# A change to a kernel

A Trainium2 kernel in raw Bass. Each change is traced through the code before it is run; then its result is given, and at the end why.

## The inputs

From the reference program:

~~~python
kernel_name = 'mk_gnn_preln_d2_gnn_r8_4f386d'
_drawn_inputs = setup_inputs
def setup_inputs(seed: int=0):
    np.random.seed(seed)
    _w = jnp.asarray
    def _rec_inputs():
        import jax
        import jax.numpy as jnp
        _gk = jax.random.key(seed)
        x = -0.0005121 + 1.001 * jax.random.normal(jax.random.fold_in(_gk, 1), (12500, 32), jnp.float32)
        src = jax.random.randint(jax.random.fold_in(_gk, 2), (400000,), 0, 12500, jnp.int32)
        dst = jax.random.randint(jax.random.fold_in(_gk, 3), (400000,), 0, 12500, jnp.int32)
        _o = jnp.argsort(dst, stable=True)
        src = src[_o]
        dst = dst[_o]
        edge_attr_32 = -9.77346e-05 + 0.999888 * jax.random.normal(jax.random.fold_in(_gk, 12), (400000, 32), jnp.float32)
        node_vec1 = jax.random.uniform(jax.random.fold_in(_gk, 13), (12500, 1), jnp.float32, 0.0, 0.999991)
        node_vec1_n2 = jax.random.uniform(jax.random.fold_in(_gk, 14), (12500, 1), jnp.float32, 0.0, 0.999991)
        return (x, src, dst, edge_attr_32, node_vec1, node_vec1_n2)
    x, src, dst, edge_attr_32, node_vec1, node_vec1_n2 = _rec_inputs()
    def _L0_gnn_setup():
        import jax, jax.numpy as jnp
        import numpy as np
        N_NODES = 12500
        N_EDGES = 200000
        D_FEAT = 32
        key = jax.random.key(seed)
        k1, k2, k3, k4, k5 = jax.random.split(key, 5)
        src_feats = jax.random.normal(k1, (N_NODES, D_FEAT), dtype=jnp.float32)
        cj = jax.random.uniform(k2, (N_NODES, 1), dtype=jnp.float32)
        ci = jax.random.uniform(k3, (N_NODES, 1), dtype=jnp.float32)
        src_idx = jax.random.randint(k4, (N_EDGES,), 0, N_NODES, dtype=jnp.int32)
        dst_idx = jax.random.randint(k5, (N_EDGES,), 0, N_NODES, dtype=jnp.int32)
        return {'src_feats': src_feats, 'cj': cj, 'ci': ci, 'src_idx': src_idx, 'dst_idx': dst_idx}
    _L0_gnn_all = _L0_gnn_setup()
    _L0_gnn_in = {k: v for k, v in _L0_gnn_all.items() if k in ()}
    del _L0_gnn_all
    def _L1_gnn_setup():
        import jax, jax.numpy as jnp
        import numpy as np
        N_NODES = 6250
        N_EDGES = 200000
        D_FEAT = 32
        key = jax.random.key(seed)
        k1, k2, k3, k4 = jax.random.split(key, 4)
        node_feat = jax.random.normal(k1, (N_NODES, D_FEAT), dtype=jnp.float32)
        edge_feat = jax.random.normal(k2, (N_EDGES, D_FEAT), dtype=jnp.float32)
        eps = jnp.zeros((1,), dtype=jnp.float32)
        src = jax.random.randint(k3, (N_EDGES,), 0, N_NODES, dtype=jnp.int64)
        dst = jax.random.randint(k4, (N_EDGES,), 0, N_NODES, dtype=jnp.int64)
        return {'node_feat': node_feat, 'edge_feat': edge_feat, 'eps': eps, 'src': src, 'dst': dst}
    _L1_gnn_all = _L1_gnn_setup()
    _L1_gnn_in = {k: v for k, v in _L1_gnn_all.items() if k in ('eps',)}
    del _L1_gnn_all
    return {'x': x, 'src': src, 'dst': dst, 'edge_attr_32': edge_attr_32, 'node_vec1': node_vec1, 'node_vec1_n2': node_vec1_n2, 'L1_gnn_eps': _L1_gnn_in['eps']}
def setup_inputs(seed=0):
    import zlib
    import numpy as np
    out = dict(_drawn_inputs(seed))
    spreads = {}
    factors = {}
    for name, (base, spread) in spreads.items():
        noise = np.random.default_rng([zlib.crc32(name.encode()), seed]).standard_normal(out[name].shape)
        drawn = base * np.exp(spread * noise) if base else spread * noise
        out[name] = jnp.asarray(drawn.astype(out[name].dtype))
    for name, factor in factors.items():
        out[name] = (out[name] * factor).astype(out[name].dtype)
    return out
~~~

## The kernel

This version passes the check below. Parts that the changes do not touch are left out, as marked.

~~~python
import concourse.bass as bass
from concourse import mybir
from contextlib import ExitStack
F32 = mybir.dt.float32
I32 = mybir.dt.int32
F16 = mybir.dt.float16
BF16 = mybir.dt.bfloat16
ALU = mybir.AluOpType
ACT = mybir.ActivationFunctionType
AX = mybir.AxisListType.X
LN_EPS = 1e-5
def gnn_two_layers(nc, x, src, dst, edge_attr, node_vec1, node_vec1_n2, eps, out):
    N, F = x.shape
    E = src.shape[0]
    P = 128
    TILES = 25
    PT = [5, 4]
    PTMAX = max(PT)
    GT = [TILES - n for n in PT]
    SUPER = P * TILES
    NS = E // SUPER
    SLOTS = 2
    assert E == NS * SUPER and NS % SLOTS == 1 and 3 < NS <= P
    WINDOW = 128
    NP = 125
    C = N // NP
    CHUNKS = 4
    CC = C // CHUNKS
    assert N == NP * C and C == CHUNKS * CC
    WINDOWS = -(-N // WINDOW)
    ACC = N + WINDOW
    LAYERS = 2
    S = 3
    J = 5
    G = C // J
    GC = CC // J
    assert C == G * J and CC == GC * J
    WIDE = F * S * J
# ... lines 39 to 47 left out
    def done(s):
        return s + SLOTS + 1
    def freed(s):
        return s + 1
    src_v = src.rearrange("(r j) -> r j", j=TILES)
    attr_v = edge_attr.rearrange("(r j) f -> r (j f)", j=TILES)
    src_pv = src.rearrange("(s p j) -> p s j", p=P, j=TILES)
    dst_pv = dst.rearrange("(s p j) -> p s j", p=P, j=TILES)
# ... lines 56 to 59 left out
    tables = [nc.dram_tensor(f"table{l}", (N, F), F32, kind="Internal").ap() for l in range(LAYERS)]
    tables_v = [t.rearrange("(p c) f -> p c f", c=C) for t in tables]
    ctx = ExitStack()
    with ctx:
        def sb(name, shape, dt=F32):
            return ctx.enter_context(nc.sbuf_tensor(name, shape, dt))
        def pb(name, shape, dt=F32):
            return ctx.enter_context(nc.psum_tensor(name, shape, dt))
        def sem(name):
            return ctx.enter_context(nc.semaphore(name))
        ident = sb("ident", [P, P])
        ident16 = sb("ident16", [P, P], F16)
        join = sb("join", [F * S, F])
        iota_sb = sb("iota_sb", [P, WINDOW])
        window_start = sb("window_start", [P, WINDOWS])
        group_key = sb("group_key", [NP, G])
# ... lines 76 to 86 stand in the diff
        std = sb("std", [NP, C])
        rstd = sb("rstd", [NP, C])
        cj = sb("cj", [NP, C])
        ci = sb("ci", [NP, C])
        parts = sb("parts", [NP, G * WIDE], BF16)
        parts_v = parts[:].rearrange("p (g f s j) -> p g j f s", f=F, s=S, j=J)
        src_key = sb("src_key", [P, NS * PTMAX], F16)
        member = sb("member", [P, NS * PTMAX, J], BF16)
        key = sb("key", [P, NS, TILES])
        dst_all = key[:].bitcast(I32)
        base = sb("base", [P, NS])
        base1 = sb("base1", [P, NS])
        base_i = sb("base_i", [P, NS], I32)
        any_beyond = sb("any_beyond", [P, 1])
        any_beyond_i = sb("any_beyond_i", [P, 1], I32)
# ... lines 102 to 109 stand in the diff
        room = dst_onehot[:].rearrange("p a b c -> p (a b c)").bitcast(F32)
        EDGES = NS * PTMAX
        row_of, col_of, group_of, scaled = (room[:, k * EDGES:(k + 1) * EDGES] for k in range(4))
        room = attr[:].rearrange("p a b c -> p (a b c)")
        src_pe = room[:, 0:EDGES].bitcast(I32).rearrange("p (s t) -> p s t", t=PTMAX)
        room = room[:, EDGES:]
        ends = room[:, 0:2 * NS].rearrange("p (k s) -> p k s", k=2)
        spread = room[0:NS, 2 * NS:2 * NS + 2 * P].rearrange("p (k c) -> p k c", k=2)
        ends_of, span, beyond = (room[0:NS, 2 * NS + 2 * P + k:2 * NS + 2 * P + k + n] for k, n in ((0, 2), (2, 1), (3, 1)))
        acc = sb("acc", [F * S, ACC])
        room = picked[:].bitcast(F32)
        far, far_dst, far_key = (room[:, k * TILES:(k + 1) * TILES] for k in range(3))
        BANK = 512
        candidates = pb("candidates", [P, PTMAX, BANK])
        agg_ps = pb("agg_ps", [P, BANK])
        agg = [agg_ps[0:F * S, k * WINDOW:(k + 1) * WINDOW] for k in range(SLOTS)]
# ... lines 126 to 133 stand in the diff
        def per_layer(name):
            return [sem(f"{name}{l}") for l in range(LAYERS)]
        def per_slot(name):
            return [[sem(f"{name}{l}_{k}") for k in range(SLOTS)] for l in range(LAYERS)]
        x_loaded = [sem(f"x_loaded{k}") for k in range(CHUNKS)]
        small_loaded = sem("small_loaded")
        src_pe_loaded = sem("src_pe_loaded")
        dst_loaded = sem("dst_loaded")
        pool_steps = sem("pool_steps")
        gathers_begun = sem("gathers_begun")
# ... lines 144 to 153 stand in the diff
        ends_turned = sem("ends_turned")
        spread_ready = sem("spread_ready")
        base_spread = sem("base_spread")
        flag_ready = sem("flag_ready")
        loaded = per_slot("loaded")
        gathered = per_slot("gathered")
        key_rows_ready = per_layer("key_rows_ready")
# ... lines 161 to 167 left out
        rows_added = sem("rows_added")
# ... lines 169 to 173 left out
        acc_zeroed = sem("acc_zeroed")
        acc_added = per_layer("acc_added")
        acc_final = sem("acc_final")
        nodes_ready = sem("nodes_ready")
        nodes_used = sem("nodes_used")
        result_ready = sem("result_ready")
        out_stored = sem("out_stored")
# ... lines 181 to 183 left out
        far_added_rows = sem("far_added_rows")
# ... lines 185 to 187 left out
        far_messages = per_layer("far_messages")
        far_key_ready = per_layer("far_key_ready")
        far_onehot = per_layer("far_onehot")
        far_agg = per_layer("far_agg")
        far_added = per_layer("far_added")
# ... lines 193 to 198 stand in the diff
            return bass.ds(s * P, P)
        def over_supertiles(eng, step):
            step(0, 0, 0, 2)
            with eng.Fori(0, (NS - 3) // 2) as i:
                step(2 * i + 1, 1, i, 2)
                step(2 * i + 2, 0, i + 1, 2)
            step(NS - 2, 1, (NS - 3) // 2, 1)
            step(NS - 1, 0, (NS - 1) // 2, 0)
        def spread_beyond(eng):
            eng.wait_ge(flag_ready, 1)
            return eng.value_load(any_beyond_i[0:1, 0:1], min_val=0, max_val=1)
        def summed(l, slot):
            return (rows if l == 0 else attr)[:, slot, :, :].rearrange("p j f -> p (j f)")
        @block.sync
        def _(sp):
            for k in range(CHUNKS):
                sp.dma_start(xs[:, chunk(k), :], x_v[:, chunk(k), :]).then_inc(x_loaded[k], 16)
            sp.dma_start(cj[:], cj_v).then_inc(small_loaded, 16)
# ... lines 217 to 222 stand in the diff
                    sp.dma_start(attr[:, slot, :, :].rearrange("p j f -> p (j f)"),
                                 attr_v[edge_rows(s), :]).then_inc(landed, 16)
            for l in range(LAYERS):
# ... lines 226 to 233 stand in the diff
                    with sp.Fori(0, NS) as s:
                        sp.wait_ge(far_added[l], s * WINDOWS + 1)
                        load(l, s, 0, far_loaded[l])
# ... lines 237 to 242 stand in the diff
            pool.iota(iota_sb[:], pattern=[[1, WINDOW]], base=0, channel_multiplier=0,
                      allow_small_or_imprecise_dtypes=True).then_inc(consts_ready, 1)
            pool.iota(window_start[:], pattern=[[WINDOW, WINDOWS]], base=0, channel_multiplier=0,
                      allow_small_or_imprecise_dtypes=True).then_inc(consts_ready, 1)
            pool.iota(group_key[:], pattern=[[P, G]], base=-MIDDLE * P, channel_multiplier=1,
                      allow_small_or_imprecise_dtypes=True).then_inc(consts_ready, 1)
            pool.iota(less_group_key[:], pattern=[[-P, G]], base=MIDDLE * P, channel_multiplier=-1,
                      allow_small_or_imprecise_dtypes=True).then_inc(consts_ready, 1)
            pool.memset(one[:], 1.0).then_inc(consts_ready, 1)
            pool.wait_ge(pool_steps, 2)
            pool.affine_select(out=ident[:], in_=ident[:], compare_op=ALU.not_equal, fill=1.0, base=0,
                               pattern=[[-1, P]], channel_multiplier=1).then_inc(consts_ready, 1)
            pool.affine_select(out=join[:], in_=join[:], compare_op=ALU.is_ge, fill=0.0, base=0,
                               pattern=[[-S, F]], channel_multiplier=1).then_inc(pool_steps, 1)
            pool.wait_ge(pool_steps, 3)
            pool.affine_select(out=join[:], in_=join[:], compare_op=ALU.is_ge, fill=0.0, base=S - 1,
                               pattern=[[S, F]], channel_multiplier=-1).then_inc(consts_ready, 1)
            def gather(l, slot, tiles, landed):
                pool.sem_inc(gathers_begun, 1)
                for j in range(tiles):
                    pool.indirect_dma_start(
                        rows[:, slot, j, :], None, tables[l],
# ... lines 265 to 273 stand in the diff
                    pool.wait_ge(table_stored[l], 16 * CHUNKS)
                    gather(l, slot, GT[slot], gathered[l][slot])
                over_supertiles(pool, step)
                with pool.If(spread_beyond(pool) > 0):
                    with pool.Fori(0, NS) as s:
                        pool.wait_ge(far_loaded[l], 16 * LOADS[l] * (s + 1))
# ... lines 280 to 287 stand in the diff
                                     scale=1.0 / F).then_inc(std_ready, 1)
            def first_part(l, slot, ready):
                nc.scalar.activation(message[:, slot, :, 0], summed(l, slot),
                                     ACT.Copy if l == 0 else ACT.Relu).then_inc(ready, 1)
# ... lines 292 to 303 stand in the diff
                        groups = range(DVE_GROUPS + b * BATCH, DVE_GROUPS + (b + 1) * BATCH)
                        for g in groups:
                            last = nc.scalar.activation(src_onehot[slot][:, g, :], key_copy[:, 0:PT[slot] * P], ACT.Abs,
                                                        bias=less_group_key[:, g:g + 1])
                        last.then_inc(distance_ready[l], 1)
                        act.wait_ge(distance_ready[l], s * ACT_BATCHES + b + 1)
                        for g in groups:
                            last = nc.scalar.activation(src_onehot[slot][:, g, :], src_onehot[slot][:, g, :], ACT.Relu,
# ... lines 312 to 317 stand in the diff
                            act.wait_ge(candidates_ready[l], s)
                        src_onehots(s + 1, 1 - slot)
                    if l == 0:
                        act.wait_ge(gathered[l][slot], GATHERED[slot] * (use + 1))
                        act.wait_ge(rows_ready[l], s + 1)
# ... lines 323 to 328 left out
                with act.If(spread_beyond(act) > 0):
                    with act.Fori(0, NS) as s:
                        if l == 0:
                            act.wait_ge(far_gathered[l], 16 * TILES * (s + 1))
# ... lines 333 to 335 left out
                        act.wait_ge(far_left[l], s + 1)
                        second_part(l, 0, far_message2[l])
            for k in range(CHUNKS):
                act.wait_ge(result_ready, k + 1)
                act.dma_start(out_v[:, chunk(k), :], xs[:, chunk(k), :]).then_inc(out_stored, 16)
# ... lines 341 to 354 stand in the diff
                                            dst_onehot[:, slot, j, :], start=(j == 0), stop=(j == TILES - 1))
                last.then_inc(finished, 1)
            for l in range(LAYERS):
                def keys(s, slot):
                    for t in range(PT[slot]):
                        column = src_key[:, bass.ds(s * PTMAX + PTMAX - PT[slot] + t, 1)].to_broadcast([P, NP])
                        last = nc.tensor.transpose(key_rows[slot][:, t * P:(t + 1) * P], column, ident16[:])
# ... lines 362 to 367 stand in the diff
                            pe.wait_ge(act_onehot_ready[l], s * ACT_BATCHES + g // BATCH - DVE_BATCHES + 1)
                        for t in range(PT[slot]):
                            last = nc.tensor.matmul(candidates[:, t, 0:WIDE], src_onehot[slot][:, g, t * P:(t + 1) * P],
# ... lines 371 to 381 stand in the diff
                    if left >= 1:
                        pe.wait_ge(picked_ready[l], s + 1)
                        candidate_rows(s + 1, 1 - slot)
                    pe.wait_ge(messages_ready[l], done(s))
                    products(slot, agg[slot], agg_ready[l])
                over_supertiles(pe, step)
                with pe.If(spread_beyond(pe) > 0):
                    with pe.Fori(0, NS) as s:
                        with pe.Fori(0, WINDOWS) as w:
                            pe.wait_ge(far_messages[l], s + 1)
                            pe.wait_ge(far_onehot[l], s * WINDOWS + w + 1)
                            pe.wait_ge(far_added[l], s * WINDOWS + w + 1)
# ... lines 394 to 400 stand in the diff
                                                join[:], start=True, stop=True)
                    last.then_inc(nodes_ready, 1)
        @block.vector
        def _(dve):
            steps = [0]
            def link(ins):
# ... lines 407 to 419 stand in the diff
                if l == 0:
# ... lines 421 to 448 stand in the diff
            link(nc.vector.tensor_copy(iota, iota_sb[:]))
            dve.wait_ge(src_pe_loaded, 16)
            src_flat = src_pe.rearrange("p s t -> p (s t)")
            link(nc.vector.tensor_scalar(scaled, src_flat, 1.0 / C, 0.5 / C - 0.5, ALU.mult, ALU.add))
            link(nc.vector.tensor_scalar(row_of, scaled, ROUND, ROUND, ALU.add, ALU.subtract))
            link(nc.vector.scalar_tensor_tensor(col_of, row_of, -float(C), src_flat, ALU.mult, ALU.add))
            link(nc.vector.tensor_scalar(scaled, col_of, 1.0 / J, 0.5 / J - 0.5, ALU.mult, ALU.add))
            link(nc.vector.tensor_scalar(group_of, scaled, ROUND, ROUND, ALU.add, ALU.subtract))
# ... lines 457 to 484 stand in the diff
                    if not (isinstance(s, int) and s == 0):
                        dve.wait_ge(distance_ready[l], s * ACT_BATCHES)
                    nc.vector.tensor_copy(key_copy[:, 0:PT[slot] * P], key_rows[slot]).then_inc(key_copied[l], 1)
                    for g in range(DVE_GROUPS):
                        one = nc.vector.tensor_scalar(src_onehot[slot][:, g, :], key_rows[slot], group_key[:, g:g + 1],
                                                      None, ALU.is_equal)
                        if g % BATCH == BATCH - 1:
                            one.then_inc(src_onehot_ready[l], 1)
                def dst_onehots(slot, keys):
                    return nc.vector.tensor_tensor(
                        dst_onehot[:, slot, :, :], iota.unsqueeze(1).to_broadcast([P, TILES, WINDOW]),
                        keys.unsqueeze(2).to_broadcast([P, TILES, WINDOW]), ALU.is_equal)
                def add_rows(slot, added):
                    nc.vector.tensor_tensor(attr[:, slot, :, :], attr[:, slot, :, :], rows[:, slot, :, :],
                                            ALU.add).then_inc(added, 1)
                def after_first_part(slot, ready):
                    if l == 0:
                        nc.vector.tensor_tensor(summed(l, slot), summed(l, slot), message[:, slot, :, 0],
                                                ALU.subtract).then_inc(ready, 1)
                    else:
                        nc.vector.scalar_tensor_tensor(summed(l, slot), summed(l, slot), 0.0, message[:, slot, :, 0],
                                                       ALU.max, ALU.subtract).then_inc(ready, 1)
                def third_part(slot, ready):
                    nc.vector.tensor_tensor(message[:, slot, :, 2], summed(l, slot), message[:, slot, :, 1],
                                            ALU.subtract).then_inc(ready, 1)
                def add_window(s, slot):
                    first = dve.value_load(base_i[0:1, bass.ds(s, 1)], min_val=0, max_val=N - 1)
                    dve.wait_ge(agg_ready[l], s + 1)
# ... lines 513 to 524 stand in the diff
                        picked[:, 0:n * WIDE].rearrange("p (t q j) -> p t q j", t=n, j=J),
                        candidates[:, 0:n, 0:WIDE].rearrange("p t (q j) -> p t q j", j=J),
                        member[:, bass.ds(s * PTMAX + PTMAX - n, n), :].unsqueeze(2).to_broadcast([P, n, F * S, J]),
                        ALU.mult).then_inc(picked_ready[l], 1)
                    dve.wait_ge(picked_ready[l], s + 1)
                    nc.vector.reduce_sum(rows[:, slot, GT[slot]:TILES, :], picked[:, 0:n * WIDE].rearrange("p (t f k) -> p t f k", t=n, f=F), AX).then_inc(rows_ready[l], 1)
                    if l == 1:
                        dve.wait_ge(rows_ready[l], s + 1)
# ... lines 533 to 547 stand in the diff
                with dve.If(spread_beyond(dve) > 0):
                    dve.sem_inc(far_added[l], 1)
                    with dve.Fori(0, NS) as s:
                        if l == 0:
                            dve.wait_ge(far_gathered[l], 16 * TILES * (s + 1))
                        else:
                            dve.wait_ge(far_gathered[l], 16 * TILES * (s + 1))
                            add_rows(0, far_added_rows)
                        keys = key[:, bass.ds(s, 1), :].rearrange("p o j -> p (o j)")
                        nc.vector.tensor_scalar(far, keys, float(WINDOW), None, ALU.is_ge).then_inc(far_steps[l], 1)
                        dve.wait_ge(far_steps[l], 2 * s + 1)
                        nc.vector.scalar_tensor_tensor(far_dst, keys, base1[:, bass.ds(s, 1)], far, ALU.add,
                                                       ALU.mult).then_inc(far_steps[l], 1)
# ... lines 561 to 564 left out
                        with dve.Fori(0, WINDOWS) as w:
                            nth = s * WINDOWS + w + 1
                            dve.wait_ge(far_steps[l], 2 * s + 2)
                            nc.vector.tensor_scalar(far_key, far_dst, window_start[:, bass.ds(w, 1)], 1.0,
                                                    ALU.subtract, ALU.subtract).then_inc(far_key_ready[l], 1)
                            dve.wait_ge(far_key_ready[l], nth)
                            dst_onehots(0, far_key).then_inc(far_onehot[l], 1)
                            dve.wait_ge(far_agg[l], nth)
                            dve.wait_ge(far_added[l], nth)
                            window = acc[:, bass.ds(w * WINDOW, WINDOW)]
                            nc.vector.tensor_tensor(window, window, agg[0], ALU.add).then_inc(far_added[l], 1)
                    dve.wait_ge(far_added[l], NS * WINDOWS + 1)
                dve.sem_inc(acc_final, 1)
# ... lines 578 to 603 stand in the diff
    import numpy as np
    import concourse.bacc as bacc
    from concourse.bass_utils import run_bass_kernel_spmd
    nc = bacc.Bacc("TRN2", target_bir_lowering=False, num_devices=1)
    arrays, args = {}, []
    for name in _INS:
# ... lines 610 to 616 left out
~~~

## The check

Each version is built for the chip and then run in the instruction-level simulator with its race detector on. The run must end, and the outputs must be finite and agree with the reference within bounds. A version can fail by a data race, a semaphore race, a deadlock, NaN or inf, wrong values, a read of memory that it has not written, or a refusal by the build. The simulator fills memory that was never written with NaN and refuses most reads of bytes that still belong to an earlier tile. The race detector takes semaphore waits and drains, with what follows from them, as order. Queue order serves between TensorE's matmuls and transposes, except in the row-tile case below; on another engine it does not order a compute instruction's write after an earlier compute instruction's read, whatever the distance. It also counts as data races, when nothing orders them, two engines on one PSUM bank and 32-partition quadrant, reads included; two matmuls from different row tiles of one tiling mode into one bank and quadrant; and two Pool instructions in which different Q7 cores both read or both write the same 16 partitions, the cores being counted from each operand's start partition. A wait on an engine's compute instruction covers its earlier compute instructions. Most reads of SBUF or PSUM bytes last written under another tensor's name are refused, padding included.

## Change 1, to the kernel above

~~~diff
--- before.py
+++ after.py
@@ -76,11 +76,11 @@
         less_group_key = sb("less_group_key", [NP, G])
         one = sb("one", [P, 1])
         ln_eps = sb("ln_eps", [P, 1])
+        zero = sb("zero", [P, 1])
         eps_in = sb("eps_in", [NP, 1])
         eps1 = sb("eps1", [NP, 1])
         xs = sb("xs", [NP, C, F])
         centered = sb("centered", [NP, C, F])
-        squares = sb("squares", [NP, CC, F])
         sums = sb("sums", [NP, C])
         mean = sb("mean", [NP, C])
         sumsq = sb("sumsq", [NP, C])
@@ -102,8 +102,14 @@
         src_i = sb("src_i", [P, SLOTS, TILES], I32)
         rows = sb("rows", [P, SLOTS, TILES, F])
         attr = sb("attr", [P, SLOTS, TILES, F])
-        message = sb("message", [P, SLOTS, TILES * F, S], BF16)
+        message_room = sb("message", [P, SLOTS * TILES * F * S], BF16)
+        message = message_room[:].rearrange("p (a e s) -> p a e s", a=SLOTS, s=S)
         src_onehot = [sb(f"src_onehot{k}", [NP, G, PT[k] * P], BF16) for k in range(SLOTS)]
+        pieces = src_onehot[0][:].rearrange("p g e -> p (g e)").bitcast(F32).rearrange("p (k c f) -> p k c f", c=CC, f=F)
+        product = [pieces[:, k, :, :] for k in range(CHUNKS)]
+        squares = [pieces[:, CHUNKS + k, :, :] for k in range(CHUNKS)]
+        pieces = message_room[0:NP, :].bitcast(F32).rearrange("p (k n) -> p k n", n=CC * F)
+        left_over = [pieces[:, k, :].rearrange("p (g j f) -> p g j f", j=J, f=F) for k in range(3)]
         key_copy = sb("key_copy", [NP, PTMAX * P], F16)
         picked = sb("picked", [P, PTMAX * WIDE], BF16)
         dst_onehot = sb("dst_onehot", [P, SLOTS, TILES, WINDOW], BF16)
@@ -126,8 +132,8 @@
         key_banks = [pb(f"key_rows{k}", [P, 2 * BANK], F16) for k in range(SLOTS)]
         key_rows = [key_banks[k][0:NP, 0:PT[k] * P] for k in range(SLOTS)]
         iota = key_banks[1][:, 2 * (BANK - WINDOW):].bitcast(F32)
-        low_ps, high_ps = candidates[0:NS, 0, 0:P], candidates[0:NS, 1, 0:P]
-        spread_ps = [candidates[:, 2 + k, 0:NS] for k in range(2)]
+        low_ps, high_ps = (agg_ps[0:NS, k * P:(k + 1) * P] for k in range(2))
+        spread_ps = [agg_ps[:, 2 * P + k * NS:2 * P + (k + 1) * NS] for k in range(2)]
         def nodes_in(k):
             pair = candidates[0:NP, 2 * (k % 2):2 * (k % 2) + 2, :].rearrange("p b n -> p (b n)")
             return pair[:, 0:CC * F].rearrange("p (c f) -> p c f", f=F)
@@ -144,10 +150,16 @@
         consts_ready = sem("consts_ready")
         ln_eps_ready = sem("ln_eps_ready")
         dve_steps = sem("dve_steps")
+        product_ready = sem("product_ready")
+        x1_ready = sem("x1_ready")
+        mean_ready = sem("mean_ready")
+        centered_ready = sem("centered_ready")
+        squares_ready = sem("squares_ready")
         var_ready = sem("var_ready")
         std_ready = sem("std_ready")
         table_ready = sem("table_ready")
         table_stored = per_layer("table_stored")
+        part1_ready = sem("part1_ready")
         parts_ready = sem("parts_ready")
         src_key_ready = sem("src_key_ready")
         ends_ready = sem("ends_ready")
@@ -193,6 +205,11 @@
         block = ctx.enter_context(nc.Block())
         def chunk(k):
             return slice(k * CC, (k + 1) * CC)
+        HELPED = CHUNKS - 1
+        def center(eng, k):
+            return eng.tensor_tensor(centered[:, chunk(k), :], xs[:, chunk(k), :], per_node(mean, k), ALU.subtract)
+        def add_product(eng, k):
+            return eng.tensor_tensor(xs[:, chunk(k), :], xs[:, chunk(k), :], product[k], ALU.add)
         def per_node(t, k):
             return t[:, chunk(k)].unsqueeze(2).to_broadcast([NP, CC, F])
         def edge_rows(s):
@@ -217,6 +234,7 @@
             sp.dma_start(ci[:], ci_v).then_inc(small_loaded, 16)
             sp.dma_start(eps_in[:], eps.partition_broadcast(NP)).then_inc(small_loaded, 16)
             sp.dma_start(src_pe, src_pv[:, :, TILES - PTMAX:TILES]).then_inc(src_pe_loaded, 16)
+            sp.dma_start(dst_all, dst_pv).then_inc(dst_loaded, 16)
             def load(l, s, slot, landed):
                 sp.dma_start(src_i[:, slot, :], src_v[edge_rows(s), :]).then_inc(landed, 16)
                 if l == 1:
@@ -226,8 +244,6 @@
                 def step(s, slot, use, left):
                     sp.wait_ge(messages_ready[l], freed(s))
                     load(l, s, slot, loaded[l][slot])
-                    if l == 0 and isinstance(s, int) and s == 0:
-                        sp.dma_start(dst_all, dst_pv).then_inc(dst_loaded, 16)
                 over_supertiles(sp, step)
                 sp.wait_ge(messages_ready[l], done(NS - 1))
                 with sp.If(spread_beyond(sp) > 0):
@@ -237,6 +253,7 @@
                     sp.wait_ge(far_added[l], NS * WINDOWS + 1)
         @block.gpsimd
         def _(pool):
+            pool.memset(zero[:], 0.0).then_inc(ln_eps_ready, 1)
             pool.memset(ln_eps[:], LN_EPS).then_inc(ln_eps_ready, 1)
             pool.memset(ident[:], 0.0).then_inc(pool_steps, 1)
             pool.memset(join[:], 1.0).then_inc(pool_steps, 1)
@@ -265,9 +282,12 @@
                         bass.IndirectOffsetOnAxis(ap=src_i[:, slot, j:j + 1], axis=0),
                     ).then_inc(landed, 16)
             for l in range(LAYERS):
-                if l == 1:
-                    pool.wait_ge(nodes_ready, CHUNKS)
-                pool.memset(acc[:], 0.0).then_inc(acc_zeroed, 1)
+                for k in range(HELPED):
+                    if l == 1:
+                        pool.wait_ge(product_ready, k + 1)
+                        add_product(pool, k).then_inc(x1_ready, 1)
+                    pool.wait_ge(mean_ready, l * HELPED + k + 1)
+                    center(pool, k).then_inc(centered_ready, 1)
                 def step(s, slot, use, left):
                     pool.wait_ge(loaded[l][slot], 16 * LOADS[l] * (use + 1))
                     pool.wait_ge(messages_ready[l], freed(s))
@@ -280,8 +300,15 @@
                         gather(l, 0, TILES, far_gathered[l])
         @block.scalar
         def _(act):
-            act.wait_ge(ln_eps_ready, 1)
+            act.wait_ge(ln_eps_ready, 2)
             act.wait_ge(consts_ready, 7)
+            def square(l, k):
+                act.wait_ge(centered_ready, l * CHUNKS + k + 1)
+                nc.scalar.activation(squares[k], centered[:, chunk(k), :], ACT.Square).then_inc(squares_ready, 1)
+            def table_part1(l, k):
+                for g in range(k * GC, (k + 1) * GC):
+                    last = nc.scalar.activation(parts_v[:, g, :, :, 0], centered[:, g * J:(g + 1) * J, :], ACT.Copy)
+                last.then_inc(part1_ready, 1)
             def deviation(l, k):
                 act.wait_ge(var_ready, l * CHUNKS + k + 1)
                 nc.scalar.activation(std[:, chunk(k)], sumsq[:, chunk(k)], ACT.Sqrt, bias=ln_eps[0:NP, 0:1],
@@ -292,12 +319,14 @@
             def second_part(l, slot, ready):
                 nc.scalar.activation(message[:, slot, :, 1], summed(l, slot), ACT.Copy).then_inc(ready, 1)
             for l in range(LAYERS):
-                deviation(l, 0)
+                square(l, 0)
                 for k in range(CHUNKS):
                     if k + 1 < CHUNKS:
-                        deviation(l, k + 1)
+                        square(l, k + 1)
+                    deviation(l, k)
                     act.wait_ge(table_ready, l * CHUNKS + k + 1)
                     act.dma_start(tables_v[l][:, chunk(k), :], centered[:, chunk(k), :]).then_inc(table_stored[l], 16)
+                    table_part1(l, k)
                 def src_onehots(s, slot):
                     act.wait_ge(key_copied[l], s + 1)
                     for b in range(ACT_BATCHES):
@@ -312,6 +341,9 @@
                                                         bias=one[0:NP, 0:1], scale=-1.0)
                         last.then_inc(act_onehot_ready[l], 1)
                 src_onehots(0, 0)
+                if l == 1:
+                    act.wait_ge(nodes_ready, CHUNKS)
+                nc.scalar.activation(acc[:], zero[0:F * S, 0:1].to_broadcast([F * S, ACC]), ACT.Copy).then_inc(acc_zeroed, 1)
                 def step(s, slot, use, left):
                     if left >= 1:
                         if not (isinstance(s, int) and s == 0):
@@ -341,14 +373,14 @@
             act.wait_ge(out_stored, 16 * CHUNKS)
         @block.tensor
         def _(pe):
-            pe.wait_ge(consts_ready, 7)
-            pe.wait_ge(ends_ready, 2)
-            for k, turned in enumerate((low_ps, high_ps)):
-                nc.tensor.transpose(turned, ends[:, k, :], ident[:]).then_inc(ends_turned, 1)
-            pe.wait_ge(spread_ready, 2)
-            for k in range(2):
-                nc.tensor.matmul(spread_ps[k], spread[:, k, :], ident[0:NS, 0:NS], start=True,
-                                 stop=True).then_inc(base_spread, 1)
+            def search_windows():
+                pe.wait_ge(ends_ready, 2)
+                for k, turned in enumerate((low_ps, high_ps)):
+                    nc.tensor.transpose(turned, ends[:, k, :], ident[:]).then_inc(ends_turned, 1)
+                pe.wait_ge(spread_ready, 2)
+                for k in range(2):
+                    nc.tensor.matmul(spread_ps[k], spread[:, k, :], ident[0:NS, 0:NS], start=True,
+                                     stop=True).then_inc(base_spread, 1)
             def products(slot, out_ps, finished):
                 for j in range(TILES):
                     last = nc.tensor.matmul(out_ps, message[:, slot, j * F:(j + 1) * F, :].rearrange("p f s -> p (f s)"),
@@ -362,6 +394,8 @@
                     last.then_inc(key_rows_ready[l], 1)
                 def candidate_rows(s, slot):
                     for g in range(G):
+                        if isinstance(s, int) and s == 0 and g % GC == 0:
+                            pe.wait_ge(parts_ready, l * CHUNKS + g // GC + 1)
                         if g % BATCH == 0 and g < DVE_GROUPS:
                             pe.wait_ge(src_onehot_ready[l], s * DVE_BATCHES + g // BATCH + 1)
                         elif g % BATCH == 0:
@@ -371,11 +405,13 @@
                                                     parts[:, g * WIDE:(g + 1) * WIDE], start=(g == 0), stop=(g == G - 1))
                     last.then_inc(candidates_ready[l], 1)
                 pe.wait_ge(src_key_ready, 2)
-                pe.wait_ge(nodes_used, 1 if l == 0 else 1 + CHUNKS)
+                if l == 1:
+                    pe.wait_ge(product_ready, CHUNKS)
                 keys(0, 0)
                 keys(1, 1)
-                pe.wait_ge(parts_ready, (l + 1) * CHUNKS)
                 candidate_rows(0, 0)
+                if l == 0:
+                    search_windows()
                 def step(s, slot, use, left):
                     if left == 2:
                         keys(s + 2, slot)
@@ -394,7 +430,8 @@
                             products(0, agg[0], far_agg[l])
                 pe.wait_ge(acc_final, l + 1)
                 for k in range(CHUNKS):
-                    pe.wait_ge(nodes_used, max(1, l * CHUNKS + k))
+                    if k > 1:
+                        pe.wait_ge(product_ready if l == 0 else nodes_used, k - 1)
                     for c in range(CC):
                         node = k * CC + c
                         last = nc.tensor.matmul(nodes_in(k)[:, c, :], acc[:, node:node + C * (NP - 1) + 1:C],
@@ -407,13 +444,17 @@
                 steps[0] += 1
                 ins.then_inc(dve_steps, 1)
                 dve.wait_ge(dve_steps, steps[0])
-            def center(l, k):
+            def mean_of(l, k):
                 link(nc.vector.reduce_sum(sums[:, chunk(k)], xs[:, chunk(k), :], AX))
-                link(nc.vector.tensor_scalar(mean[:, chunk(k)], sums[:, chunk(k)], 1.0 / F, None, ALU.mult))
-                link(nc.vector.tensor_tensor(centered[:, chunk(k), :], xs[:, chunk(k), :], per_node(mean, k), ALU.subtract))
-                link(nc.vector.tensor_tensor(squares[:], centered[:, chunk(k), :], centered[:, chunk(k), :], ALU.mult))
-                nc.vector.reduce_sum(sumsq[:, chunk(k)], squares[:], AX).then_inc(var_ready, 1)
-                dve.wait_ge(var_ready, l * CHUNKS + k + 1)
+                last = nc.vector.tensor_scalar(mean[:, chunk(k)], sums[:, chunk(k)], 1.0 / F, None, ALU.mult)
+                if k < HELPED:
+                    last.then_inc(mean_ready, 1)
+                else:
+                    link(last)
+                    center(nc.vector, k).then_inc(centered_ready, 1)
+            def sum_squares(l, k):
+                dve.wait_ge(squares_ready, l * CHUNKS + k + 1)
+                nc.vector.reduce_sum(sumsq[:, chunk(k)], squares[k], AX).then_inc(var_ready, 1)
             def table_rows(l, k):
                 dve.wait_ge(std_ready, l * CHUNKS + k + 1)
                 link(nc.vector.reciprocal(rstd[:, chunk(k)], std[:, chunk(k)]))
@@ -421,28 +462,28 @@
                     link(nc.vector.tensor_tensor(rstd[:, chunk(k)], rstd[:, chunk(k)], cj[:, chunk(k)], ALU.mult))
                 nc.vector.scalar_tensor_tensor(centered[:, chunk(k), :], centered[:, chunk(k), :], 0.0,
                                                per_node(rstd, k), ALU.max, ALU.mult).then_inc(table_ready, 1)
-            def table_parts(l):
-                dve.wait_ge(table_ready, (l + 1) * CHUNKS)
-                for k in range(CHUNKS):
-                    part = [parts_v[:, k * GC:(k + 1) * GC, :, :, i] for i in range(S)]
-                    whole = centered[:, chunk(k), :].rearrange("p (g j) f -> p g j f", j=J)
-                    left = squares[:].rearrange("p (g j) f -> p g j f", j=J)
-                    link(nc.vector.tensor_copy(part[0], whole))
-                    link(nc.vector.tensor_tensor(left, whole, part[0], ALU.subtract))
-                    link(nc.vector.tensor_copy(part[1], left))
-                    nc.vector.tensor_tensor(part[2], left, part[1], ALU.subtract).then_inc(parts_ready, 1)
-                    dve.wait_ge(parts_ready, l * CHUNKS + k + 1)
+            def table_parts(l, k):
+                dve.wait_ge(table_ready, l * CHUNKS + k + 1)
+                dve.wait_ge(part1_ready, l * CHUNKS + k + 1)
+                part = [parts_v[:, k * GC:(k + 1) * GC, :, :, i] for i in range(S)]
+                whole = centered[:, chunk(k), :].rearrange("p (g j) f -> p g j f", j=J)
+                left = left_over[k % len(left_over)]
+                link(nc.vector.tensor_tensor(left, whole, part[0], ALU.subtract))
+                link(nc.vector.tensor_copy(part[1], left))
+                nc.vector.tensor_tensor(part[2], left, part[1], ALU.subtract).then_inc(parts_ready, 1)
+                dve.wait_ge(parts_ready, l * CHUNKS + k + 1)
             for l in range(LAYERS):
                 dve.sem_inc(messages_ready[l], SLOTS)
-            dve.wait_ge(x_loaded[0], 16)
-            center(0, 0)
-            for k in range(CHUNKS):
-                if k == 0:
-                    dve.wait_ge(small_loaded, 48)
-                if k + 1 < CHUNKS:
-                    dve.wait_ge(x_loaded[k + 1], 16)
-                    center(0, k + 1)
-                table_rows(0, k)
+            for i in range(CHUNKS + 3):
+                if i < CHUNKS:
+                    dve.wait_ge(x_loaded[i], 16)
+                    mean_of(0, i)
+                if 0 <= i - 2 < CHUNKS:
+                    sum_squares(0, i - 2)
+                if 0 <= i - 3 < CHUNKS:
+                    if i == 3:
+                        dve.wait_ge(small_loaded, 48)
+                    table_rows(0, i - 3)
             link(nc.vector.tensor_scalar(eps1[:], eps_in[:], 1.0, None, ALU.add))
             dve.wait_ge(consts_ready, 7)
             nc.vector.tensor_copy(ident16[:], ident[:]).then_inc(src_key_ready, 1)
@@ -457,28 +498,31 @@
             link(nc.vector.scalar_tensor_tensor(col_of, group_of, -float(J), col_of, ALU.mult, ALU.add))
             link(nc.vector.tensor_scalar(group_of, group_of, float(P), -float(MIDDLE * P), ALU.mult, ALU.add))
             nc.vector.tensor_tensor(src_key[:], group_of, row_of, ALU.add).then_inc(src_key_ready, 1)
-            link(nc.vector.tensor_tensor(
-                member[:], iota_sb[:, 0:J].unsqueeze(1).to_broadcast([P, EDGES, J]),
-                col_of.unsqueeze(2).to_broadcast([P, EDGES, J]), ALU.is_equal))
-            table_parts(0)
-            dve.wait_ge(dst_loaded, 16)
-            nc.vector.tensor_reduce(ends[:, 0, :], dst_all, AX, ALU.min).then_inc(ends_ready, 1)
-            nc.vector.tensor_reduce(ends[:, 1, :], dst_all, AX, ALU.max).then_inc(ends_ready, 1)
-            dve.wait_ge(ends_turned, 2)
-            link(nc.vector.tensor_reduce(ends_of[:, 0:1], low_ps, AX, ALU.min))
-            link(nc.vector.tensor_reduce(ends_of[:, 1:2], high_ps, AX, ALU.max))
-            link(nc.vector.tensor_tensor(span, ends_of[:, 1:2], ends_of[:, 0:1], ALU.subtract))
-            link(nc.vector.tensor_scalar(beyond, span, float(WINDOW), None, ALU.is_ge))
-            nc.vector.tensor_copy(spread[:, 0, :], ends_of[:, 0:1].to_broadcast([NS, P])).then_inc(spread_ready, 1)
-            nc.vector.tensor_copy(spread[:, 1, :], beyond.to_broadcast([NS, P])).then_inc(spread_ready, 1)
-            dve.wait_ge(base_spread, 2)
-            link(nc.vector.tensor_copy(base[:], spread_ps[0]))
-            link(nc.vector.tensor_copy(base_i[:], spread_ps[0]))
-            link(nc.vector.reduce_max(any_beyond[:], spread_ps[1], AX))
-            nc.vector.tensor_copy(any_beyond_i[:], any_beyond[:]).then_inc(flag_ready, 1)
-            dve.sem_inc(nodes_used, 1)
-            link(nc.vector.tensor_scalar(base1[:], base[:], 1.0, None, ALU.add))
-            link(nc.vector.tensor_tensor(key[:], dst_all, base[:].unsqueeze(2).to_broadcast([P, NS, TILES]), ALU.subtract))
+            def search_windows():
+                dve.wait_ge(dst_loaded, 16)
+                nc.vector.tensor_reduce(ends[:, 0, :], dst_all, AX, ALU.min).then_inc(ends_ready, 1)
+                nc.vector.tensor_reduce(ends[:, 1, :], dst_all, AX, ALU.max).then_inc(ends_ready, 1)
+                link(nc.vector.tensor_tensor(
+                    member[:], iota_sb[:, 0:J].unsqueeze(1).to_broadcast([P, EDGES, J]),
+                    col_of.unsqueeze(2).to_broadcast([P, EDGES, J]), ALU.is_equal))
+                dve.wait_ge(ends_turned, 2)
+                link(nc.vector.tensor_reduce(ends_of[:, 0:1], low_ps, AX, ALU.min))
+                link(nc.vector.tensor_reduce(ends_of[:, 1:2], high_ps, AX, ALU.max))
+                link(nc.vector.tensor_tensor(span, ends_of[:, 1:2], ends_of[:, 0:1], ALU.subtract))
+                link(nc.vector.tensor_scalar(beyond, span, float(WINDOW), None, ALU.is_ge))
+                nc.vector.tensor_copy(spread[:, 0, :], ends_of[:, 0:1].to_broadcast([NS, P])).then_inc(spread_ready, 1)
+                nc.vector.tensor_copy(spread[:, 1, :], beyond.to_broadcast([NS, P])).then_inc(spread_ready, 1)
+            def place_windows():
+                dve.wait_ge(base_spread, 2)
+                link(nc.vector.tensor_copy(base[:], spread_ps[0]))
+                link(nc.vector.tensor_copy(base_i[:], spread_ps[0]))
+                link(nc.vector.reduce_max(any_beyond[:], spread_ps[1], AX))
+                nc.vector.tensor_copy(any_beyond_i[:], any_beyond[:]).then_inc(flag_ready, 1)
+                link(nc.vector.tensor_scalar(base1[:], base[:], 1.0, None, ALU.add))
+            def window_keys(some):
+                n = len(range(NS)[some])
+                link(nc.vector.tensor_tensor(key[:, some, :], dst_all[:, some, :],
+                                             base[:, some].unsqueeze(2).to_broadcast([P, n, TILES]), ALU.subtract))
             for l in range(LAYERS):
                 def src_onehots(s, slot):
                     dve.wait_ge(key_rows_ready[l], s + 1)
@@ -513,12 +557,28 @@
                     dve.wait_ge(acc_added[l], s + 1)
                     window = acc[:, bass.ds(first, WINDOW)]
                     nc.vector.tensor_tensor(window, window, agg[slot], ALU.add).then_inc(acc_added[l], 1)
+                table_parts(l, 0)
                 src_onehots(0, 0)
+                for k in range(1, CHUNKS):
+                    table_parts(l, k)
+                if l == 0:
+                    search_windows()
+                src_onehots(1, 1)
+                if l == 0:
+                    place_windows()
+                    window_keys(slice(0, 1))
                 dve.wait_ge(acc_zeroed, l + 1)
                 dve.sem_inc(acc_added[l], 1)
                 def step(s, slot, use, left):
-                    if left >= 1:
+                    first = isinstance(s, int) and s == 0
+                    if left >= 1 and not first:
                         src_onehots(s + 1, 1 - slot)
+                    def edge_windows():
+                        if slot == 1 and left == 2:
+                            dve.wait_ge(key_rows_ready[l], s + 3)
+                        dst_onehots(slot, key[:, bass.ds(s, 1), :].rearrange("p o j -> p (o j)"))
+                    if left == 0:
+                        edge_windows()
                     dve.wait_ge(candidates_ready[l], s + 1)
                     n = PT[slot]
                     nc.vector.tensor_tensor(
@@ -533,15 +593,18 @@
                         dve.wait_ge(gathered[l][slot], GATHERED[slot] * (use + 1))
                         dve.wait_ge(loaded[l][slot], 16 * LOADS[l] * (use + 1))
                         add_rows(slot, rows_added)
-                    if slot == 1 and left == 2:
-                        dve.wait_ge(key_rows_ready[l], s + 3)
-                    dst_onehots(slot, key[:, bass.ds(s, 1), :].rearrange("p o j -> p (o j)"))
+                    if left > 0:
+                        edge_windows()
                     dve.wait_ge(message1_ready[l], s + 1)
                     after_first_part(slot, message1_left[l])
-                    if not (isinstance(s, int) and s == 0):
+                    if not first:
                         add_window(s - 1, 1 - slot)
                     dve.wait_ge(message2_ready[l], s + 1)
                     third_part(slot, messages_ready[l])
+                    if first and l == 0:
+                        window_keys(slice(1, NS))
+                    elif first:
+                        link(nc.vector.scalar_tensor_tensor(xs[:], centered[:], eps1[:, 0:1], xs[:], ALU.mult, ALU.add))
                 over_supertiles(dve, step)
                 add_window(NS - 1, 0)
                 dve.wait_ge(acc_added[l], NS + 1)
@@ -578,26 +641,28 @@
                 def read_nodes(k):
                     dve.wait_ge(nodes_ready, l * CHUNKS + k + 1)
                 if l == 0:
-                    def x1(k):
+                    dve.wait_ge(table_stored[0], 16 * CHUNKS)
+                    for k in range(CHUNKS):
                         read_nodes(k)
-                        nc.vector.tensor_tensor(squares[:], nodes_in(k), per_node(ci, k), ALU.mult).then_inc(nodes_used, 1)
-                        dve.wait_ge(nodes_used, k + 2)
-                        link(nc.vector.tensor_tensor(xs[:, chunk(k), :], xs[:, chunk(k), :], squares[:], ALU.add))
-                        center(1, k)
-                    dve.wait_ge(table_stored[0], 16 * CHUNKS)
-                    x1(0)
-                    for k in range(CHUNKS):
-                        if k + 1 < CHUNKS:
-                            x1(k + 1)
-                        table_rows(1, k)
-                    table_parts(1)
-                    link(nc.vector.scalar_tensor_tensor(xs[:], centered[:], eps1[:, 0:1], xs[:], ALU.mult, ALU.add))
+                        nc.vector.tensor_tensor(product[k], nodes_in(k), per_node(ci, k), ALU.mult).then_inc(product_ready, 1)
+                        if k == HELPED:
+                            dve.wait_ge(product_ready, k + 1)
+                            link(add_product(nc.vector, k))
+                        if k > 0:
+                            sum_squares(1, k - 1)
+                        if k < HELPED:
+                            dve.wait_ge(x1_ready, k + 1)
+                        mean_of(1, k)
+                        if k > 0:
+                            table_rows(1, k - 1)
+                    sum_squares(1, HELPED)
+                    table_rows(1, HELPED)
                 else:
                     for k in range(CHUNKS):
                         read_nodes(k)
                         nc.vector.tensor_tensor(xs[:, chunk(k), :], xs[:, chunk(k), :], nodes_in(k),
                                                 ALU.add).then_inc(nodes_used, 1)
-                        dve.wait_ge(nodes_used, CHUNKS + k + 2)
+                        dve.wait_ge(nodes_used, k + 1)
                         dve.sem_inc(result_ready, 1)
 _INS = ['x', 'src', 'dst', 'edge_attr_32', 'node_vec1', 'node_vec1_n2', 'L1_gnn_eps']
 def kernel(**inputs):
~~~

### Trace

**Step 1. The hunks in order.**
- `zero` is added. The separate `squares` tensor goes.
- `message` becomes a view of `message_room`. `product` and `squares` alias `src_onehot[0]`, and `left_over` aliases `message_room`.
- `low_ps`, `high_ps` and `spread_ps` move from `candidates` to `agg_ps`.
- New semaphores are `product_ready`, `x1_ready`, `mean_ready`, `centered_ready`, `squares_ready` and `part1_ready`.
- `HELPED = 3`, with `center(eng, k)` and `add_product(eng, k)`.
- The `dst_all` load moves ahead of the supertiles.
- Pool zeroes `zero`, loses the `acc` memset, and adds products and centres chunks 0 to 2.
- ACT squares, writes part 0 and zeroes `acc`.
- PE defers the window search and waits on `parts_ready` per chunk. `product_ready` replaces some `nodes_used` waits.
- DVE splits `center` into `mean_of` and `sum_squares`, reorders the preamble, splits the window keys, moves the `xs` update into step 0, and pipelines the layer turn.

**Step 2. Do the aliases fit?** C = 100, CC = 25, G = 20 and PT[0] = 5. `src_onehot[0]` holds 20 * 640 * 2 = 25600 bytes, or 6400 F32, which is exactly 8 pieces of 800. `message_room` holds 4800 BF16 = 2400 F32, exactly 3 pieces of 800. Each view keeps its tensor's own name. In `agg_ps` the last column used is 256 + 2 * 125 = 506, below 512.

**Step 3. Can the window search collide in the `agg_ps` bank?** PE writes both transposes, and DVE waits for `ends_turned` 2. PE writes the spreads after `spread_ready` 2, which follows linked DVE reads. DVE then waits for `base_spread` 2. The first `products` waits for `messages_ready[l]` at `done(0)` = 3. DVE supplies only 2 of that by `sem_inc`, so the third comes from `third_part`, after those reads.

**Step 4. Does `left_over` meet live messages?** In layer 0, ACT's first message write waits for `rows_ready`, raised after all four `table_parts`. In layer 1, DVE has passed `nodes_ready`, so PE's products are finished. Chunk 3 reuses piece 0, whose reads were linked on DVE.

**Step 5. Is the one-hot room free?** In layer 0, `sum_squares` reads `squares[k]` and no longer waits for its own `var_ready`. Does the later DVE write in `src_onehots(0, 0)` follow that read? ACT's `deviation` waits for `var_ready` and raises `std_ready`, and `table_rows` waits for `std_ready`. That chain orders it. In layer 1 Pool reads `product[0..2]`, and `dve.wait_ge(x1_ready, k + 1)` covers those reads. `product[3]` is read by a linked DVE add.

**Step 6. Who raises `centered_ready`, and who waits?** Pool runs
`center(pool, k).then_inc(centered_ready, 1)` for k = 0, 1, 2.
DVE runs
`center(nc.vector, k).then_inc(centered_ready, 1)` for k = 3.
ACT waits with `act.wait_ge(centered_ready, l * CHUNKS + k + 1)`, then reads chunk k. The count names a chunk only if DVE's increment comes after Pool's three.

**Step 7. Layer 0 by hand.**
- i = 0: DVE waits for `x_loaded[0]`, and `mean_of(0, 0)` raises `mean_ready` to 1.
- i = 1: `mean_ready` reaches 2.
- i = 2: `mean_ready` reaches 3, then `sum_squares(0, 0)` waits for `squares_ready` 1. This proves only that ACT squared chunk 0, hence `centered_ready` was at least 1.
- i = 3: `mean_of(0, 3)` comes first. It waits for `x_loaded[3]`, links its sum and mean, and issues `center` with an increment of `centered_ready`. Only afterwards does `sum_squares(0, 1)` wait for `squares_ready` 2.

Nothing makes DVE wait for Pool's centres of chunks 1 and 2 before its increment. `mean_ready` runs from DVE to Pool and gives no reverse order. The `x_loaded` waits concern DMA, and `link` concerns `dve_steps`.

**Step 8. What can meet ACT's waits?** For k = 1 the wait is for 2, which Pool 0 + Pool 1 or Pool 0 + DVE 3 can meet. For k = 2 the wait is for 3, which Pool 0, 1, 2 or Pool 0, 1 + DVE 3 can meet. In the second case of each, `squares[k]` is read from a chunk that Pool may still be writing. Pool probably finishes first in simulated time: a centre covers 800 elements, and DVE has three means, a squares sum and the fourth mean and centre. That is likelihood, not order. The Trainium skill's overview says that engines run in parallel and synchronize only through semaphores, and no semaphore closes this gap.

**Step 9. Does layer 1 share it?** At k = 3, `sum_squares(1, 2)` precedes `mean_of(1, 3)` and waits for `squares_ready` 7. ACT reached 7 only after `centered_ready` 7, that is layer 0's four and Pool's three. DVE's eighth is therefore ordered. Layer 0 lacks the matching wait.

**Step 10. Are the other new semaphores single-sourced?** `mean_ready` and `product_ready` come from DVE, `x1_ready` from Pool, and `squares_ready` and `part1_ready` from ACT. The second `ln_eps_ready` increment is Pool's too, and ACT now waits for 2.

**Step 11. Are the moved waits enough?** PE's `keys(0, 0)` in layer 1 waits for `product_ready` 4, after every DVE read of `nodes_in`. For k = 2 and 3 of the node join, the waits of 1 and 2 cover the reused bank pairs. `iota` shares key bank 1: at s = 0, `src_onehots(1, 1)` has waited for `keys(1, 1)`. In the last step, the early `edge_windows` meets no further keys, since `keys(s + 2, slot)` needs `left == 2`. ACT zeroes `acc` in layer 1 after `nodes_ready` 4, and DVE waits for `acc_zeroed` 2.

**Step 12. Is there a cycle or an illegal operand?** In layer 0, PE turns the window ends after `candidate_rows(0, 0)`. That needs `parts_ready` 4 and both onehot shares, which DVE and ACT give before DVE waits for `ends_turned`. Pool's new operands are all in SBUF. ACT's `zero` broadcast is an SBUF input. No cycle and no refusal shows.

**Step 13. Weighing.** The aliases and PSUM moves close. What stays open is the two-engine count on `centered_ready` in layer 0: ACT's waits for 2 and 3 can be met by DVE's chunk 3 increment. It stands on the first pass of the preamble, whatever the numbers turn out to be. A race on `centered` would follow from it, but the first fault is the ambiguous wait. A semaphore race is the forecast.

Verdict before the run: it fails with a semaphore race (chance of passing: 6 in 100).

### Result

The version failed with a semaphore race.

~~~text
SemaphoreRace: DVE (I-3484) increments semaphore 115:centered_ready from 3 to 4 and is not ordered after Activation (I-1162)'s wait for it >= 2, which can be met by Pool (I-243) (incremented it to 2) and also by this update: on hardware the wait may pass after either.
~~~

## Trying a fix

Steps 6 to 8 found this. DVE (I-3484) is the chunk 3 `center` in layer 0, taking `centered_ready` from 3 to 4. Activation (I-1162) waits for >= 2, chunk 1, meant for Pool (I-243). A DVE wait for Pool's three increments orders it, without ACT's later squares.

~~~diff
--- before.py
+++ after.py
@@ -452,4 +452,5 @@
                 else:
                     link(last)
+                    dve.wait_ge(centered_ready, l * CHUNKS + HELPED)
                     center(nc.vector, k).then_inc(centered_ready, 1)
             def sum_squares(l, k):
~~~

DVE's increment now follows all three Pool increments, so it follows those that ACT's waits for 2 and 3 count. Pool's centres need only `mean_ready` 1 to 3, already raised, so no cycle forms; waiting for `squares_ready` 3 would have closed one through `table_ready`. Layer 1 waits for 7, already reached. No space or count changes. The risk is a second fault hidden among the aliases and moved waits, which the trace found closed. Chance of passing: 83 in 100.

The patched version passed the check.

The run confirms that DVE's wait for Pool's three increments closes the race, and that the reused rooms and moved waits raise no second one; the patched version was not run on a chip. The patch cures the fault: each of ACT's waits now names its chunk. It gives up an overlap, since in layer 0 DVE's chunk 3 centre can no longer start while Pool is still centring.

## Why change 1 failed

The message reports the missing order after the wait. The rule is that where an increment from another engine could meet a wait in place of the intended one, it must be ordered after that wait, or after the increments that the wait counted. The patch supplies the second order.

Before the change, DVE centred and squared every chunk itself, and ACT's wait in `deviation` was for `var_ready`, which DVE alone raised.

A chip could be harmed. The Trainium skill's overview says that engines run in parallel and synchronize only through semaphores, so ACT could square chunk 1 or 2 while Pool is still writing it. Not run on a chip.

The trace in hindsight. The forecast of the trace was right. Steps 6 to 8 decided it, with step 7 placing DVE's increment before its wait for `squares_ready` 2. The wait for 3 that step 8 adds was open by the same code, though the message does not name it; the patch closes both.

Step 9 recounts correctly: layer 1 waits for `squares_ready` 4 + 2 + 1 = 7 before chunk 3 is centred.

Step 4 has one false phrase, "whose reads were linked on DVE". Only the `tensor_copy` read of piece 0 is linked. The last read, in the `part[2]` subtraction, is closed by `dve.wait_ge(parts_ready, l * CHUNKS + k + 1)`. Its conclusion stands.

The patched version keeps the aliases and PSUM moves printed here, so its pass supports steps 2 to 5, 11 and 12.

To carry over. When part of a chunked loop moves to a second engine but both engines still raise one counting semaphore, check for each wait whether the other engine's increment could fill the count before the intended one. An order enforced by a wait in one layer may be missing in the layer whose software pipeline is arranged differently.
